# A change to a kernel

A Trainium2 kernel in raw Bass for eight cores. Each change is traced through the code before it is run; then its result is given, and at the end why.

## The inputs

From the reference program:

~~~python
kernel_name = 'mk_prb_d1_jaxref_2048_a9c745'
~~~

The reference program's inputs, by name, type and shape, before any split over the cores:

~~~text
L0_attn_x: float32 [2, 8192, 2048]
L0_attn_Wq: float32 [2048, 2048]
L0_attn_bq: float32 [2048]
L0_attn_Wk: float32 [2048, 512]
L0_attn_bk: float32 [512]
L0_attn_Wv: float32 [2048, 512]
L0_attn_bv: float32 [512]
L0_attn_Wo: float32 [2048, 2048]
L0_attn_bo: float32 [2048]
L0_ffn_wq_gate: int32 [5632, 2048]
L0_ffn_s_gate: float32 [5632]
L0_ffn_wq_up: int32 [5632, 2048]
L0_ffn_s_up: float32 [5632]
L0_ffn_wq_down: int32 [2048, 5632]
L0_ffn_s_down: float32 [2048]
~~~

## The kernel

This version passes the check below. Parts that the changes do not touch are left out, as marked.

~~~python
import collections
import contextlib
import math
import numpy as np
import concourse.bass as bass
import concourse.mybir as mybir
from concourse.bass_utils import run_bass_kernel_spmd
F32 = mybir.dt.float32
BF16 = mybir.dt.bfloat16
U8 = mybir.dt.uint8
AF = mybir.ActivationFunctionType
ALU = mybir.AluOpType
AX = mybir.AxisListType
T = 8192
D = 2048
OWN = 2048
NCH = 16
NHT = 44
NSLOT = 5
EXPS = 1.0 / math.sqrt(128.0)
LN_EPS = 1e-5
UNITS = [(s, h) for s in range(4) for h in range(16)]
PAIRS = [(u, p) for u, (s, _) in enumerate(UNITS) for p in range(8 * (s + 1))]
PAIR_NO = {up: i for i, up in enumerate(PAIRS)}
RING = [(s, g, j) for s in range(4) for g in range(4) for j in range(s + 1)]
RING_NO = {c: n for n, c in enumerate(RING)}
JOB_MM = {"T": 8, "K": 16, "V": 16, "KN": 4, "CK": 1, "Q": 16, "QN": 4, "CQ": 1, "AT": 4, "WO": 16}
# ... lines 28 to 43 stand in the diff
            big = [x for pair in zip(vs, qs) for x in pair] + qs[4:] + ks
            for t, (_, inside) in zip(nxt, vs + ks):
                inside.append((7, t))
# ... lines 47 to 53 left out
        else:
            big = [x for pair in zip(vs, ks) for x in pair]
# ... lines 56 to 75 left out
def schedule():
    bg = collections.deque((job, collections.deque(inside)) for job, inside in job_order())
    cost = {job: JOB_COST[job[0]] / JOB_MM[job[0]] for job, _ in bg}
    seq = []
    at = [0]
    pending = collections.deque()
    done = set()
    def small(job):
        seq.append(("J", job, 0, JOB_MM[job[0]]))
        done.add(job)
        return JOB_COST[job[0]]
    def step_job(n, i):
        job, inside = bg[0]
# ... lines 89 to 93 left out
        m0 = at[0]
        m1 = min(16, m0 + max(1, n), inside[0][0] if inside else 16)
        seq.append(("J", job, m0, m1))
        at[0] = m1
# ... lines 98 to 103 left out
        while job not in done:
# ... lines 105 to 107 left out
        for n, (job, inside) in enumerate(bg):
# ... lines 109 to 113 left out
    def blocked(units_done):
        if not bg:
# ... lines 116 to 123 stand in the diff
    marker = {0: ("Q", 1, 6), 1: ("Q", 2, 6), 2: ("Q", 3, 6), 3: ("WO", 15, 2)}
# ... lines 125 to 154 left out
    for o in range(16):
        seq.append(("J", ("WO", o, 3), 0, 16))
    return seq
# ... lines 158 to 169 stand in the diff
        _open = _m1 < 16
    if _m0 == 0:
        if JOB_MM[_job[0]] == 16:
            _b = _bank
        elif _open:
            _b = 1 - _bank
        else:
            _b = _bank = 1 - _bank
        JOB_NO[_job] = len(JOB_NO)
        JOB_BANK[_job] = (_b, len(BANK_JOBS[_b]))
        BANK_JOBS[_b].append(_job)
SEQ_END = {it[1]: x for x, it in enumerate(SEQ) if it[0] == "J" and it[3] == JOB_MM[it[1][0]]}
SEQ_AV = {it[1]: x for x, it in enumerate(SEQ) if it[0] == "AV"}
WO_LIST = [j for j in JOB_NO if j[0] == "WO"]
WO_NO = {j: n for n, j in enumerate(WO_LIST)}
ROPE_LIST = [j for j in sorted(SEQ_END, key=SEQ_END.get) if j[0] in ("K", "Q")]
ROPE_NO = {j: n for n, j in enumerate(ROPE_LIST)}
WOW_NO = {(o, 0): o for o in range(16)}
WOW_NO.update({(o, 1): 16 + o for o in range(16)})
def wow_buf(k):
# ... lines 190 to 196 stand in the diff
def seq_columns():
    total, at = 0, []
    for it in SEQ:
# ... lines 200 to 202 left out
        elif it[0] == "AV":
            total += 1032
        elif it[0] == "J":
# ... lines 206 to 220 stand in the diff
    took = {"T": 0.7, "V": 0.7, "KN": 1.0, "CK": 0.3, "QN": 0.8, "CQ": 0.3, "AT": 0.55, "WO": 0.8,
            "K": 0.1}
    begins = [c / 2300.0 for c in SEQ_COLS]
# ... lines 224 to 245 left out
    order = []
# ... lines 247 to 250 left out
        item, us, earliest = c[2].pop(0)
# ... lines 252 to 255 left out
    for x, it in enumerate(SEQ):
# ... lines 257 to 260 left out
        if us:
            while chains:
# ... lines 263 to 265 left out
                    break
# ... lines 267 to 278 stand in the diff
            x1 = starts[("T", a + 1, 0)]
            chains.append([begins[x1] - 0.5, x1, [(("ST", a + 2, k), 0.62 if k < 3 else 1.0, 0.0)
                                                  for k in range(4)]])
        elif kind in ("K", "Q"):
            x1 = rope_until[x]
            chains.append([begins[x1] - 0.3, x1, [(("RO", it[1], k), t, ends[x] + 1.2)
                                                  for k, t in enumerate((0.7, 0.7, 0.7, 0.8, 0.5))]])
    for c in list(chains):
        while c in chains:
# ... lines 288 to 293 stand in the diff
    x_own = nc.dram_tensor("x_ownT", [16, 128, OWN], F32, kind="ExternalInput").ap()
    wq = nc.dram_tensor("wq_t", [128, 16, 2048], F32, kind="ExternalInput").ap()
# ... lines 296 to 302 left out
    ktab_in = nc.dram_tensor("ktab", [16, 128, 1024], F32, kind="ExternalInput").ap()
# ... lines 304 to 306 left out
    kt_scr = nc.dram_tensor("kt_scr", [4, 128, T], BF16, kind="Internal").ap()
    v_scr = nc.dram_tensor("v_scr", [4, 128, 64, 129], BF16, kind="Internal").ap()
# ... lines 309 to 314 stand in the diff
        return nc.alloc_sbuf_tensor_at(name, shape, dt, offset=off).ap()
    top = [16896]
    def take(name, shape, dt):
        size = int(np.prod(shape[1:])) * {F32: 4, BF16: 2, U8: 1}[dt]
        ap = at(name, top[0], shape, dt)
        top[0] += (size + 31) & ~31
        return ap
# ... lines 322 to 325 left out
    xb = [take(f"xb{i}", [128, D], F32) for i in range(2)]
    ktab = take("ktab_s", [128, 1024], F32)
    kb = [take(f"kb{i}", [128, 512], F32) for i in range(2)]
    R2 = top[0]
    xoT = take("xoT", [128, 16, 512], BF16)
    wqb = [take(f"wqb{i}", [128, 2048], BF16) for i in range(2)]
    xnb = [take(f"xnb{i}", [128, D], BF16) for i in range(2)]
    R3 = top[0]
    kring = [take(f"kring{i}", [128, 2048], BF16) for i in range(NSLOT)]
# ... lines 335 to 344 stand in the diff
    qtab = take("qtab_s", [128, 1024], F32)
    R3_END = top[0]
# ... lines 347 to 356 left out
    mv = [take(f"mv{i}", [128, 2], F32) for i in range(2)]
    rstd = [take(f"rstd{i}", [128, 1], F32) for i in range(2)]
# ... lines 359 to 364 left out
    mkb = take("mkb", [128, 4], F32)
# ... lines 366 to 371 stand in the diff
    ccol = take("ccol", [128, 16], F32)
    assert top[0] <= 229376, top[0]
    xe = [at(f"xe{i}", R3 + 8192 * i, [128, D], F32) for i in range(4)]
# ... lines 375 to 380 stand in the diff
    WOB = [R1 + 71680, R1 + 75776, R3, R3 + 4096 * NSLOT]
    wob = [at(f"wob{i}", WOB[i], [128, 2048], BF16) for i in range(4)]
    xt = [at(f"xt{i}", R1 + 81920 + 2048 * i, [128, 512], F32) for i in range(3)]
    gu = at("gu", R1, [128, NHT, 1024], BF16)
    xnf = at("xnf", R2, [128, 16, 1024], BF16)
# ... lines 386 to 401 left out
    with contextlib.ExitStack() as stack:
        def sem(name):
            return stack.enter_context(nc.semaphore(name))
# ... lines 405 to 407 left out
        s_vones = sem("v_ones")
        s_wst = [sem(f"wkv_ld{i}") for i in range(6)]
        s_wkv = sem("wkv_cast")
        s_x_ld = [sem(f"x_ld{i}") for i in range(2)]
# ... lines 412 to 426 stand in the diff
        s_dgk = sem("k_max_diag")
# ... lines 428 to 431 left out
        s_cc = sem("c_ready")
# ... lines 433 to 439 stand in the diff
        s_m = sem("p_masked")
        s_av = sem("av_pair")
# ... lines 442 to 448 stand in the diff
        s_g_ld = [sem(f"g_ld{i}") for i in range(2)]
# ... lines 450 to 459 left out
        s_dm = sem("d_mm")
# ... lines 461 to 485 stand in the diff
            if 2 <= j < 6:
                e.wait_ge(s_xe_ld[j - 2], 16)
            else:
# ... lines 489 to 502 stand in the diff
                e.dma_start(out=out[m % 16][:, c0:c0 + 512], in_=dst[tc][:]
                            ).then_inc(s_out[tc], 16)
            e.dma_start(out=xb[0][:], in_=x_in[0:128, :]).then_inc(s_x_ld[0], 16)
            e.dma_start(out=idm_f[:], in_=idm_in[:, :]).then_inc(s_id, 16)
            def load_wkv(i):
                src = wv if i < 4 else wk
                e.dma_start(out=wst[i][:], in_=src[:, 2048 * (i % 4):2048 * (i % 4 + 1)]
                            ).then_inc(s_wst[i % 6], 16)
# ... lines 511 to 542 stand in the diff
                            if v >= 3:
                                job_evicted(e, WO_LIST[v - 3])
                            elif v == 2:
                                roped(e, "Q", 3, 15)
                            else:
                                roped(e, "K", 15, 3)
# ... lines 549 to 587 stand in the diff
                            e.dma_start(out=ft_scr[h][:, s * 512:(s + 1) * 512],
                                        in_=fstg[a % 2][:]).then_inc(s_fst[a % 2], 16)
                            if a == 47:
                                e.wait_ge(s_fst[0], 384)
                                e.wait_ge(s_fst[1], 384)
                                job_done(e, ("K", 15, 3))
                                e.dma_start(out=feat[2][:, :, :], in_=ft_pv[:, :, 1024:1536]
                                            ).then_inc(s_feat[2], 16)
                        elif kind == "WO":
                            w = WO_NO[job]
# ... lines 598 to 617 stand in the diff
                                ).then_inc(s_ring[n % NSLOT], 16)
                    e.dma_start(out=vring[n % NSLOT][:, :, :],
                                in_=v_scr[g][:, 16 * j:16 * j + 16, :]
                                ).then_inc(s_ring[n % NSLOT], 16)
# ... lines 622 to 652 left out
            store_out(31, 1)
# ... lines 654 to 666 stand in the diff
                    s, h = UNITS[u]
                    em = 2 * p - 16 * s
                    if em >= 0:
                        if em % 4 == 2:
                            if i >= 4:
                                e.wait_ge(s_av, i - 3)
# ... lines 673 to 680 left out
                elif it[0] == "J" and it[3] == JOB_MM[it[1][0]]:
# ... lines 682 to 687 stand in the diff
                            e.dma_start(out=wqb[0][:], in_=wq[:, 0]).then_inc(s_wq_ld[0], 16)
                            e.dma_start(out=wqb[1][:], in_=wq[:, 1]).then_inc(s_wq_ld[1], 16)
                        job_evicted(e, *[("T", 4 * a + t, hf) for t in range(4) for hf in range(2)])
                        if a % 4 == 0 and a:
                            job_done(e, ("Q", a // 4 - 1, 15))
                            e.wait_ge(s_xost, 16 * (a // 4))
# ... lines 694 to 696 left out
                            in_=xnT[a % 2].rearrange("p a (t c) -> p a t c", t=4)[:, :, :, 0:32]
# ... lines 698 to 707 stand in the diff
                            load_wo(1)
                    elif kind == "CQ":
                        e.wait_ge(s_crt, 4 * a + b + 1)
                        if a:
# ... lines 712 to 728 stand in the diff
                count[0] += 1
                ins.then_inc(s_seq, 1)
            def settle(e):
                e.wait_ge(s_seq, count[0])
# ... lines 733 to 740 left out
            def ln_stats(j, k):
# ... lines 742 to 747 stand in the diff
                    settle(e)
                    e.bn_aggr(out=mv[i][:], in_=stats[i].rearrange("p a c -> p (a c)")
                              ).then_inc(s_var, 1)
            def ln_norm(j):
                i = j % 2
                e.wait_ge(s_rstd, j + 1)
                if j >= 2:
                    job_done(e, ("T", j - 2, 1))
                e.tensor_scalar(out=xnb[i][:], in0=xbuf[j][:], scalar1=mv[i][:, 0:1],
                                scalar2=rstd[i][:], op0=ALU.subtract,
                                op1=ALU.mult).then_inc(s_xn, 1)
            def cast_gate_up(n):
# ... lines 760 to 766 left out
                e.tensor_scalar(out=wub[pp][:], in0=wu8[pp][:], scalar1=-128.0, scalar2=None,
                                op0=ALU.add).then_inc(s_uc, 1)
            def cast_down(m):
# ... lines 770 to 772 left out
                e.tensor_scalar(out=wdb[m % 2][:], in0=wd8[m % 2][:], scalar1=-128.0,
                                scalar2=None, op0=ALU.add).then_inc(s_dc, 1)
            for k in range(4):
# ... lines 776 to 782 stand in the diff
                tab = ktab if kind == "K" else qtab
                n = 4 * a + b
                dest = ktst[n % 2][:] if kind == "K" else qt[:, b * 512:(b + 1) * 512]
                if k == 0:
                    if b == 0 and kind == "K":
                        e.wait_ge(s_ktab, 16 * (a + 1))
# ... lines 789 to 817 left out
            for item in VORDER:
# ... lines 819 to 828 left out
                if it[0] == "AV":
# ... lines 830 to 842 left out
                    continue
# ... lines 844 to 850 stand in the diff
                        job_done(e, ("K", r - 2, 3))
                        e.wait_ge(s_own, r - 1)
                    job_done(e, job)
                    e.tensor_copy(out=xnT[r % 2][:, 8 * b:8 * b + 8,
                                                 (j % 4) * 128:(j % 4 + 1) * 128],
                                  in_=BKH[bank].rearrange("p (a c) -> p a c", a=8)
                                  ).then_inc(free, 1)
# ... lines 858 to 923 left out
            for F in range(2):
# ... lines 925 to 943 left out
                for m in range(16 * F, 16 * F + 16):
# ... lines 945 to 948 left out
                    for tc in range(2):
# ... lines 950 to 953 left out
                        e.scalar_tensor_tensor(out=dst[tc][:], in0=BK[2 * (m % 4) + tc],
                                               scalar=sds[:, m % 16:m % 16 + 1], in1=acc[tc][:],
                                               op0=ALU.mult, op1=ALU.add).then_inc(s_dev, 1)
        def scalar_program(e):
            def root(j):
                e.wait_ge(s_var, j + 1)
                e.activation(out=lnv[:], in_=mv[j % 2][:, 1:2], func=AF.Ln, bias=eps_c[:]
                             ).then_inc(s_lnv, 1)
# ... lines 962 to 978 stand in the diff
                    e.activation(out=cln[:], in_=csq[n % 2][:], func=AF.Ln).then_inc(s_cln, 1)
# ... lines 980 to 982 left out
                    e.activation(out=croot[:], in_=cln[:], func=AF.Exp, scale=0.5,
                                 bias=cb_c[:]).then_inc(s_crt, 1)
                if it[0] == "S":
# ... lines 986 to 991 left out
                    e.wait_ge(s_s, i + 1)
                    if i >= 4:
                        e.wait_ge(s_av, i - 3)
                    e.activation(out=ptb[i % 4][:, :, c0:512], in_=SB[i % 2][:, :, c0:512],
                                 func=AF.Exp, scale=EXPS, bias=ccol[:, h:h + 1]).then_inc(s_p, 1)
# ... lines 997 to 1003 stand in the diff
                        if n == 0:
# ... lines 1005 to 1008 left out
                        e.activation(out=kb[n % 2][:], in_=BK[bank], func=AF.Identity,
                                     bias=bias).then_inc(free, 1)
                    elif kind == "T" and on_scalar(job):
                        r = a // 4
                        if r >= 2 and a % 4 == 0:
                            job_done(e, ("K", r - 2, 3))
                            e.wait_ge(s_own, r - 1)
                        job_done(e, job)
                        e.activation(out=xnT[r % 2][:, 8 * b:8 * b + 8,
# ... lines 1018 to 1039 stand in the diff
                    e.wait_ge(s_g, 2 * n + tc + 1)
                    if n >= 2:
                        e.wait_ge(s_gu, 2 * (n - 2) + tc + 1)
                    e.activation(out=fgo[2 * (n % 2) + tc][:], in_=BK[4 * (n % 2) + tc],
                                 func=AF.Silu, scale=sgs[:, ht:ht + 1]).then_inc(s_gs, 1)
        def tensor_program(e):
# ... lines 1046 to 1075 left out
            for x, it in enumerate(SEQ):
                if it[0] == "S":
# ... lines 1078 to 1082 left out
                    if p == 0:
                        roped(e, "Q", s, h)
                    if p % 8 == 0 and h % 4 == 0:
# ... lines 1086 to 1091 stand in the diff
                                      lhsT=kring[n % NSLOT][:, kt * 128:(kt + 1) * 128],
                                      rhs=qt[:, h * 512 + c0:(h + 1) * 512], start=True, stop=True)
                    mm.then_inc(s_s, 1)
# ... lines 1095 to 1119 left out
                else:
# ... lines 1121 to 1126 left out
                    if m0 == 0:
# ... lines 1128 to 1136 left out
                        elif kind == "CK":
# ... lines 1138 to 1144 stand in the diff
                            e.wait_ge(s_qsq, 16 * a + 4 * b + 4)
                        elif kind == "CQ":
                            e.wait_ge(s_dgq, 4 * a + b + 1)
                        elif kind == "AT":
# ... lines 1149 to 1155 stand in the diff
                                job_evicted(e, *[("AT", u, 0) for u in range(48, 64)])
                    for m in range(m0, m1):
# ... lines 1158 to 1180 left out
                        elif kind == "CQ":
                            mm = e.matmul(out=BK[bank][:, 0:4], lhsT=ones4[:], rhs=dgq[:],
# ... lines 1183 to 1189 stand in the diff
                                             in_=attb[a % 2][:, m * 128:(m + 1) * 128],
                                             identity=ident_bf[:])
                        else:
                            wb = wow_buf(WOW_NO[(a, 0 if b < 3 else 1)])[0]
# ... lines 1194 to 1240 left out
    wq = np.asarray(L0_attn_Wq, dtype=np.float32)
# ... lines 1242 to 1277 left out
        ktab = np.stack([_rope_tables(perm[512 * r:512 * (r + 1)]) for r in range(16)])
# ... lines 1279 to 1303 left out
~~~

## The check

Each version is built for the chip and then run in the instruction-level simulator with its race detector on. The run must end, and the outputs must be finite and agree with the reference within bounds. A version can fail by a data race, a semaphore race, a deadlock, NaN or inf, wrong values, a read of memory that it has not written, or a refusal by the build. The simulator fills memory that was never written with NaN and refuses most reads of bytes that still belong to an earlier tile. The race detector takes semaphore waits and drains, with what follows from them, as order. Queue order serves between TensorE's matmuls and transposes, except in the row-tile case below; on another engine it does not order a compute instruction's write after an earlier compute instruction's read, whatever the distance. It also counts as data races, when nothing orders them, two engines on one PSUM bank and 32-partition quadrant, reads included; two matmuls from different row tiles of one tiling mode into one bank and quadrant; and two Pool instructions in which different Q7 cores both read or both write the same 16 partitions, the cores being counted from each operand's start partition. A wait on an engine's compute instruction covers its earlier compute instructions. Most reads of SBUF or PSUM bytes last written under another tensor's name are refused, padding included.

## Change 1, to the kernel above

~~~diff
--- before.py
+++ after.py
@@ -28,16 +28,21 @@
 JOB_COST = {"T": 2.5, "K": 16, "V": 16, "KN": 4, "CK": 1, "Q": 16, "QN": 4, "CQ": 1, "AT": 1.2, "WO": 16}
 def job_order():
     jobs = []
-    for r in range(NCH):
+    for r in range(1, NCH):
         nxt = [("T", 4 * (r + 1) + i // 2, i % 2) for i in range(8)] if r + 1 < NCH else []
         vs = [(("V", r, i), []) for i in range(4)]
         ks = [(("K", r, i), []) for i in range(4)]
-        if r == 0:
-            big = vs + ks
-            for i in range(3):
-                vs[i][1].extend([(3, ("T", i + 1, 0)), (9, ("T", i + 1, 1))])
-            for i in range(4):
-                ks[i][1].extend([(4, nxt[2 * i]), (10, nxt[2 * i + 1])])
+        if r == 1:
+            big = vs[0:3] + ks[0:1] + vs[3:4] + ks[1:4]
+            for i in range(2):
+                vs[i][1].extend([(3, ("T", 6 + i, 0)), (9, ("T", 6 + i, 1))])
+            vs[2][1].append((7, nxt[0]))
+            ks[0][1].append((7, nxt[1]))
+            ks[0][1].append((13, ("KN", 0, 0)))
+            vs[3][1].append((7, nxt[2]))
+            ks[1][1].extend([(4, nxt[3]), (10, nxt[4])])
+            ks[2][1].extend([(4, nxt[5]), (10, nxt[6])])
+            ks[3][1].append((7, nxt[7]))
         elif r % 4 == 0:
             s = r // 4 - 1
             qs = [(("Q", s, h), []) for h in range(16)]
@@ -116,8 +121,26 @@
             return True
         job = bg[0][0]
         return job[0] == "Q" and job[1] > 0 and (job[1] - 1) * 16 + job[2] >= units_done
-    small(("T", 0, 0))
-    small(("T", 0, 1))
+    def part(kind, i, m0, m1):
+        seq.append(("J", (kind, 0, i), m0, m1))
+        if m1 == 16:
+            done.add((kind, 0, i))
+    for t in range(4):
+        small(("T", t, 0))
+        small(("T", t, 1))
+        if t < 3:
+            for i in range(t + 1):
+                part("V", i, 4 * t if i < t else 0, 4 * t + 4)
+    for i in range(4):
+        part("V", i, 12 if i < 3 else 0, 16)
+    for q in range(4):
+        if q == 2:
+            small(("T", 4, 0))
+            small(("T", 4, 1))
+        for i in range(4):
+            part("K", i, 4 * q, 4 * q + 4)
+            if q == 3 and i < 2:
+                small(("T", 5, i))
     flush(("CQ", 0, 0), -1)
     seq.append(("S", 0))
     seq.append(("S", 1))
@@ -158,12 +181,19 @@
 SEQ = schedule()
 JOB_NO = {}
 JOB_BANK = {}
-BANK_JOBS = ([], [])
+BANK_JOBS = tuple([] for _ in range(8))
 _bank, _open = 0, False
 for _it in SEQ:
     if _it[0] != "J":
         continue
     _job, _m0, _m1 = _it[1:]
+    if _job[0] in ("K", "V") and _job[1] == 0:
+        if _m0 == 0:
+            _b = 2 + (_job[2] if _job[0] == "V" else (4 + _job[2]) % 6)
+            JOB_NO[_job] = len(JOB_NO)
+            JOB_BANK[_job] = (_b, len(BANK_JOBS[_b]))
+            BANK_JOBS[_b].append(_job)
+        continue
     if JOB_MM[_job[0]] == 16:
         if _m0 == 0:
             _bank = 1 - _bank
@@ -190,7 +220,7 @@
     if k < 16:
         return k % 2, k // 2
     b = (k - 14) % 4
-    return b, (k - 16) // 4 + (8 if b < 2 else 0)
+    return b, (k - 16) // 4
 def ring_last_pair(n):
     s, g, j = RING[n]
     return PAIR_NO[(16 * s + 4 * g + 3, 8 * j + 7)]
@@ -206,15 +236,7 @@
             total += (it[3] - it[2]) * (512 if JOB_MM[it[1][0]] == 16 else 128)
     return at
 SEQ_COLS = seq_columns()
-def ring_trigger():
-    at = {}
-    for n, (s, g, j) in enumerate(RING):
-        x = SEQ_END[("K", 4 * j + 3, 3)]
-        if n >= NSLOT:
-            x = max(x, SEQ_AV[ring_last_pair(n - NSLOT)])
-        at.setdefault(x, []).append(n)
-    return at
-RING_AT = ring_trigger()
+NORM_ACT = 20
 def on_scalar(job):
     return (job[0] == "V" and job[1] < 4) or (job[0] == "T" and job[1] < 16 and job[2] == 1)
 def vector_order():
@@ -267,12 +289,12 @@
                 step(min(late or fit, key=lambda c: c[0]))
             now = max(now, ends[x]) + us
             order.append(("U", x))
-        if it[0] == "J" and it[1] == ("T", 0, 1) and it[3] == 8:
-            order.extend([("ST", 1, k) for k in range(4)] + [("LN", 1)])
+        if it[0] == "J" and it[1] == ("T", 0, 0) and it[3] == 8:
+            order.extend([("ST", 1, k) for k in range(4)])
         if it[0] != "J" or it[3] != JOB_MM[it[1][0]]:
             continue
         kind, a, b = it[1]
-        if kind == "T" and b == 0 and 2 <= a + 1 < 64:
+        if kind == "T" and b == 0 and NORM_ACT <= a + 1 < 64:
             x1 = starts[("T", a + 1, 0)]
             chains.append([begins[x1] - 0.5, x1, [(("LN", a + 1), 1.4, ends[x])]])
         elif kind == "T" and b == 1 and a + 2 < 64:
@@ -288,6 +310,45 @@
             step(c)
     return order
 VORDER = vector_order()
+def places_behind_vector():
+    stores, loads, waiting = {}, {}, []
+    for item in VORDER:
+        if item[0] == "RO" and item[2] == 3 and item[1][0] == "K" or item[0] == "LN":
+            waiting.append(item)
+        elif item[0] == "U":
+            for what in waiting:
+                if what[0] == "RO":
+                    stores[what[1]] = max(item[1], SEQ_END[what[1]])
+                elif what[1] + 2 < 64:
+                    loads[what[1] + 2] = max(item[1], SEQ_END[("T", what[1] - 1, 0)])
+            waiting = []
+    for j in range(8, NORM_ACT + 2):
+        loads[j] = SEQ_END[("T", j - 3, 0)]
+    return stores, loads
+K_STORE, X_LOAD = places_behind_vector()
+X_AT = {}
+for _j in sorted(X_LOAD):
+    X_AT.setdefault(X_LOAD[_j], []).append(_j)
+K_AT = {}
+for _job in sorted(K_STORE, key=ROPE_NO.get):
+    K_AT.setdefault(K_STORE[_job], []).append(_job)
+RING_AHEAD = 81920
+def ring_trigger():
+    at = {}
+    first_use = {RING_NO[(s, h // 4, p // 8)]: i for i, (u, p) in reversed(list(enumerate(PAIRS)))
+                 for s, h in [UNITS[u]]}
+    seq_s = {it[1]: x for x, it in enumerate(SEQ) if it[0] == "S"}
+    for n, (s, g, j) in enumerate(RING):
+        x = K_STORE[("K", 4 * j + 3, 3)]
+        if n >= NSLOT:
+            x = max(x, SEQ_AV[ring_last_pair(n - NSLOT)])
+        need = seq_s[first_use[n]]
+        while SEQ_COLS[x + 1] < SEQ_COLS[need] - RING_AHEAD:
+            x += 1
+        at.setdefault(x, []).append(n)
+    assert all(x > SEQ_END[("Q", 0, 15)] for x, ns in at.items() if NSLOT - 1 in ns)
+    return at
+RING_AT = ring_trigger()
 def build_program():
     nc = bass.Bass("TRN2", target_bir_lowering=False)
     x_in = nc.dram_tensor("x_perm", [T, D], F32, kind="ExternalInput").ap()
@@ -309,6 +370,8 @@
     xo_scr = nc.dram_tensor("xo_scr", [16, 128, OWN], BF16, kind="Internal").ap()
     ft_scr = nc.dram_tensor("ft_scr", [16, 128, OWN], BF16, kind="Internal").ap()
     acc_scr = nc.dram_tensor("acc_scr", [16, 128, OWN], F32, kind="Internal").ap()
+    wq_scr = nc.dram_tensor("wq_scr", [128, 16, 2048], BF16, kind="Internal").ap()
+    wo_scr = nc.dram_tensor("wo_scr", [128, 16, 2048], BF16, kind="Internal").ap()
     xo_pv = xo_scr.rearrange("a p c -> p a c")
     ft_pv = ft_scr.rearrange("a p c -> p a c")
     def at(name, off, shape, dt):
@@ -335,10 +398,12 @@
     vring = [take(f"vring{i}", [128, 16, 129], BF16) for i in range(NSLOT)]
     qt = take("qt", [128, 16 * 512], BF16)
     ptb = [take(f"ptb{i}", [128, 2, 512], BF16) for i in range(4)]
+    AT0 = top[0]
     attb = [take(f"attb{i}", [128, 512], BF16) for i in range(2)]
     fstg = [take(f"fstg{i}", [128, 512], BF16) for i in range(2)]
     ktst = [take(f"ktst{i}", [128, 512], BF16) for i in range(2)]
     vst = [take(f"vst{i}", [128, 4, 129], BF16) for i in range(2)]
+    vstx = [at(f"vstx{i}", AT0 + 2048 * i, [128, 4, 129], BF16) for i in range(2)]
     t1 = take("t1", [128, 512], F32)
     rb = take("rb", [128, 512], F32)
     sqb = [take(f"sqb{i}", [128, 512], BF16) for i in range(4)]
@@ -366,6 +431,9 @@
     csq = [take(f"csq{i}", [128, 4], F32) for i in range(2)]
     cln = take("cln", [128, 4], F32)
     croot = take("croot", [128, 4], F32)
+    negm = take("negm", [128, 1], F32)
+    warm = take("warm", [128, 1], F32)
+    nmr = take("nmr", [128, 1], F32)
     lnv = take("lnv", [128, 1], F32)
     eps_c = take("eps_c", [128, 1], F32)
     cb_c = take("cb_c", [128, 1], F32)
@@ -375,6 +443,8 @@
     idm_f = at("idm_f", R3 + 32768, [128, 256], F32)
     WST = [QT, QT + 8192, QT + 16384, R2, R2 + 8192, R2 + 16384, QT, QT + 8192]
     wst = [at(f"wst{i}", WST[i], [128, 2048], F32) for i in range(8)]
+    wq0 = [wqb[0], wqb[1], at("wq0_2", R3 + 4096 * (NSLOT - 1), [128, 2048], BF16),
+           at("wq0_3", R3 + 4096 * NSLOT + 4128 * (NSLOT - 1), [128, 2048], BF16)]
     xbuf = [xb[0], xb[1]] + xe + [xb[j % 2] for j in range(6, 64)]
     feat = [at(f"feat{i}", R1 + 16384 * i, [128, 16, 512], BF16) for i in range(4)]
     ost = [at(f"ost{i}", R1 + 65536 + 2048 * i, [128, 512], F32) for i in range(3)]
@@ -412,15 +482,21 @@
         s_xe_ld = [sem(f"xe_ld{i}") for i in range(4)]
         s_ktab = sem("ktab_ld")
         s_qtab = sem("qtab_ld")
-        s_wq_ld = [sem(f"wq_ld{i}") for i in range(2)]
+        s_wq_ld = [sem(f"wq_ld{i}") for i in range(4)]
+        s_wqb_ld = [sem(f"wq_bf_ld{i}") for i in range(2)]
+        s_wob_ld = [sem(f"wo_bf_ld{i}") for i in range(4)]
+        s_wqst = [sem(f"wq_st{i}") for i in range(4)]
+        s_wost = [sem(f"wo_st{i}") for i in range(2)]
         s_ring = [sem(f"ring_ld{i}") for i in range(NSLOT)]
         s_var = sem("variance")
         s_lnv = sem("ln_variance")
+        s_negm = sem("negative_mean")
         s_rstd = sem("rstd")
+        s_nmr = sem("negative_mean_rstd")
         s_xn = sem("xn")
         s_seq = sem("vector_order")
-        s_bgmm = [sem(f"bg_mm{i}") for i in range(2)]
-        s_bgev = [sem(f"bg_free{i}") for i in range(2)]
+        s_bgmm = [sem(f"bg_mm{i}") for i in range(8)]
+        s_bgev = [sem(f"bg_free{i}") for i in range(8)]
         s_rope = sem("roped")
         s_ksq = sem("k_squares")
         s_qsq = sem("q_squares")
@@ -433,7 +509,7 @@
         s_own = sem("own_copied")
         s_kst = [sem(f"k_st{i}") for i in range(2)]
         s_vst = [sem(f"v_st{i}") for i in range(2)]
-        s_vst0 = [sem(f"v_st_first{i}") for i in range(2)]
+        s_vst0 = [sem(f"v_st_first{i}") for i in range(4)]
         s_xost = sem("own_st")
         s_s = sem("scores")
         s_p = sem("p_ready")
@@ -442,7 +518,7 @@
         s_att = sem("att_ready")
         s_fst = [sem(f"feat_st{i}") for i in range(2)]
         s_feat = [sem(f"feat_ld{i}") for i in range(3)]
-        s_wo_ld = [sem(f"wo_ld{i}") for i in range(4)]
+        s_wo_ld = [sem(f"wo_ld{i}") for i in range(2)]
         s_xt = [sem(f"xt_ld{i}") for i in range(3)]
         s_ost = [sem(f"acc_st{i}") for i in range(3)]
         s_xnf = sem("xnf_ld")
@@ -461,25 +537,29 @@
         s_dev = sem("d_evicted")
         s_out = [sem(f"out_st{i}") for i in range(2)]
         def bank_of(job):
-            return 6 + JOB_BANK[job][0]
+            b = JOB_BANK[job][0]
+            return 6 + b if b < 2 else b - 2
         def job_done(e, job):
             b, k = JOB_BANK[job]
             e.wait_ge(s_bgmm[b], k + 1)
         def roped(e, *job):
             e.wait_ge(s_rope, ROPE_NO[job] + 1)
         def job_evicted(e, *jobs):
-            for b in range(2):
+            for b in range(8):
                 n = max([JOB_BANK[j][1] + 1 for j in jobs if JOB_BANK[j][0] == b], default=0)
                 if n:
                     e.wait_ge(s_bgev[b], n)
         def store_v(e, a, b):
             job_evicted(e, ("V", a, b))
             e.dma_start(out=v_scr[:, :, 4 * a + b, :].rearrange("g p c -> p g c"),
-                        in_=vst[b % 2][:, :, :]).then_inc((s_vst if a else s_vst0)[b % 2], 16)
+                        in_=v_buffer(a, b)[:, :, :]
+                        ).then_inc(s_vst[b % 2] if a else s_vst0[b], 16)
+        def v_buffer(a, b):
+            return vstx[b - 2] if a == 0 and b >= 2 else vst[b % 2]
         def v_buffer_free(e, a, b):
             n = 4 * a + b
-            if 2 <= n < 6:
-                e.wait_ge(s_vst0[b % 2], 16 * (n // 2))
+            if 4 <= n < 6:
+                e.wait_ge(s_vst0[b % 2], 16)
             elif n >= 6:
                 e.wait_ge(s_vst[b % 2], 16 * ((n - 4) // 2))
         def x_loaded(e, j):
@@ -489,14 +569,25 @@
                 e.wait_ge(s_x_ld[j % 2], 16 if j < 2 else 16 * ((j - 6) // 2 + 2))
         def kv_stored(e, g, r):
             e.wait_ge(s_kst[g % 2], 16 * (2 * r + g // 2 + 1))
-            for i in range(2):
-                e.wait_ge(s_vst0[i], 32)
-                if r:
+            for i in range(4):
+                e.wait_ge(s_vst0[i], 16)
+            if r:
+                for i in range(2):
                     e.wait_ge(s_vst[i], 32 * r)
         LAST_JOBS = sorted(JOB_NO, key=JOB_NO.get)[-2:]
         NPAIR = len(PAIRS)
         EARLY = PAIR_NO[(59, 31)]
         def sync_program(e):
+            def load_wo(k):
+                b, o = wow_buf(k)[0], k % 16
+                if k < 18:
+                    e.wait_ge(s_wost[o % 2], 16 * (o // 2 + 1))
+                else:
+                    e.wait_ge(s_wost[0], 128)
+                    e.wait_ge(s_wost[1], 128)
+                e.dma_start(out=wob[b][:], in_=wo_scr[:, o]).then_inc(s_wob_ld[b], 16)
+            def load_wq(n):
+                e.dma_start(out=wqb[n % 2][:], in_=wq_scr[:, n % 16]).then_inc(s_wqb_ld[n % 2], 16)
             def store_out(m, tc):
                 c0 = m // 16 * 1024 + tc * 512
                 e.wait_ge(s_dev, 2 * m + tc + 1)
@@ -511,32 +602,34 @@
             def load_x(j):
                 e.dma_start(out=xbuf[j][:], in_=x_in[128 * j:128 * (j + 1), :]).then_inc(
                     s_xe_ld[j - 2] if 2 <= j < 6 else s_x_ld[j % 2], 16)
-            for i in range(4):
+            for i in range(3):
                 load_wkv(i)
-            for j in range(1, 4):
-                load_x(j)
+                load_x(i + 1)
+            load_wkv(3)
             load_wkv(4)
             load_wkv(5)
+            load_x(4)
             e.dma_start(out=cst[:], in_=cst_in[:, :]).then_inc(s_const, 16)
+            e.wait_ge(s_wkv, 1)
+            load_wkv(6)
+            load_x(5)
+            e.wait_ge(s_wkv, 2)
+            load_wkv(7)
             e.dma_start(out=ktab[:], in_=ktab_in[0]).then_inc(s_ktab, 16)
-            for i in range(6, 8):
-                e.wait_ge(s_wkv, i - 5)
-                load_wkv(i)
-            load_x(4)
-            load_x(5)
             for j in range(6, 8):
                 e.wait_ge(s_xn, j - 5)
                 load_x(j)
             e.dma_start(out=qtab[:], in_=qtab_in[0]).then_inc(s_qtab, 16)
             for x, it in enumerate(SEQ):
+                for j in X_AT.get(x, ()):
+                    e.wait_ge(s_xn, j - 1)
+                    load_x(j)
                 if it[0] == "J":
                     job, m0, m1 = it[1:]
                     kind, a, b = job
-                    if m1 == JOB_MM["T"] and kind == "T" and b == 0 and 8 <= a + 3 < 64:
-                        e.wait_ge(s_xn, a + 2)
-                        e.dma_start(out=xb[(a + 1) % 2][:],
-                                    in_=x_in[(a + 3) * 128:(a + 4) * 128, :]
-                                    ).then_inc(s_x_ld[(a + 1) % 2], 16)
+                    if m0 == 0 and kind == "Q" and a == 0:
+                        e.wait_ge(s_wq_ld[b % 4], 16 * (b // 4 + 1))
+                        e.dma_start(out=wq_scr[:, b], in_=wq0[b % 4][:]).then_inc(s_wqst[b % 4], 16)
                     if m0 == 0 and kind == "WO":
                         w = WO_NO[job]
                         for v in range(3) if w == 0 else [w + 2] if w + 2 < 64 else []:
@@ -549,39 +642,34 @@
                             o, st = WO_LIST[v][1:]
                             e.dma_start(out=xt[v % 3][:], in_=x_own[o][:, st * 512:(st + 1) * 512]
                                         ).then_inc(s_xt[v % 3], 16)
+                    if m1 == JOB_MM[kind] and kind == "Q" and 15 <= 16 * a + b < 62:
+                        job_done(e, job)
+                        if (a, b) == (0, 15):
+                            for i in range(4):
+                                e.wait_ge(s_wqst[i], 64)
+                            load_wq(16)
+                        load_wq(16 * a + b + 2)
+                    if m1 == JOB_MM[kind] and kind == "WO" and (b == 3 or (b == 2 and a >= 14)):
+                        k = a + (20 if b == 3 else 4)
+                        if k < 32:
+                            job_done(e, job)
+                            load_wo(k)
                     if m1 == JOB_MM[kind]:
-                        if kind == "K":
-                            n = 4 * a + b
-                            roped(e, "K", a, b)
-                            e.dma_start(out=kt_scr[b][:, a * 512:(a + 1) * 512],
-                                        in_=ktst[n % 2][:]).then_inc(s_kst[n % 2], 16)
-                            if b == 3 and a + 1 < NCH:
-                                e.dma_start(out=ktab[:], in_=ktab_in[a + 1]).then_inc(s_ktab, 16)
-                        elif kind == "V":
+                        if kind == "V":
                             if a:
                                 store_v(e, a, b)
-                        elif kind == "KN" and a % 4 == 3:
-                            s = a // 4
-                            roped(e, "K", a, 3)
-                            e.wait_ge(s_own, a + 1)
-                            e.dma_start(out=xo_pv[:, :, s * 512:(s + 1) * 512],
-                                        in_=xoT[:, :, :]).then_inc(s_xost, 16)
-                            if s == 3:
-                                for i in range(2):
-                                    e.wait_ge(s_fst[0], 128 * (i + 1))
-                                    e.wait_ge(s_fst[1], 128 * (i + 1))
-                                    e.dma_start(out=feat[i][:, :, :],
-                                                in_=ft_pv[:, :, i * 512:(i + 1) * 512]
-                                                ).then_inc(s_feat[i], 16)
+                        elif kind == "Q" and a == 3 and b in (2, 5):
+                            i = b // 3
+                            job_evicted(e, ("KN", 15, 0))
+                            e.wait_ge(s_own, 16)
+                            e.wait_ge(s_fst[0], 128 * (i + 1))
+                            e.wait_ge(s_fst[1], 128 * (i + 1))
+                            e.dma_start(out=feat[i][:, :, :], in_=ft_pv[:, :, i * 512:(i + 1) * 512]
+                                        ).then_inc(s_feat[i], 16)
                         elif kind == "Q" and b == 15:
                             if a < 3:
                                 roped(e, "Q", a, 15)
                                 e.dma_start(out=qtab[:], in_=qtab_in[a + 1]).then_inc(s_qtab, 16)
-                            else:
-                                job_done(e, job)
-                                e.wait_ge(s_xost, 64)
-                                e.dma_start(out=xnf[:, :, :], in_=xo_pv[:, :, 0:1024]
-                                            ).then_inc(s_xnf, 16)
                         elif kind == "AT" and a < 48:
                             job_evicted(e, job)
                             s, h = UNITS[a]
@@ -598,20 +686,37 @@
                             job_evicted(e, job)
                             e.dma_start(out=acc_scr[a][:, b * 512:(b + 1) * 512],
                                         in_=ost[w % 3][:]).then_inc(s_ost[w % 3], 16)
+                            if (a, b) == (2, 0):
+                                e.wait_ge(s_xost, 64)
+                                e.dma_start(out=xnf[:, :, :], in_=xo_pv[:, :, 0:1024]
+                                            ).then_inc(s_xnf, 16)
                 if it == ("AV", EARLY):
-                    e.wait_ge(s_s, EARLY + 1)
+                    e.wait_ge(s_av, EARLY + 1)
+                    load_wo(16)
+                    load_wo(17)
                     e.dma_start(out=wg8[0][:], in_=wg_d[:, 0]).then_inc(s_g_ld[0], 16)
                     e.dma_start(out=wu8[0][:], in_=wu_d[:, 0]).then_inc(s_u_ld[0], 16)
                 elif it[0] == "F":
                     e.wait_ge(s_av, NPAIR)
                     e.dma_start(out=wg8[1][:], in_=wg_d[:, 1]).then_inc(s_g_ld[1], 16)
                     e.dma_start(out=wu8[1][:], in_=wu_d[:, 1]).then_inc(s_u_ld[1], 16)
+                for kind, a, b in K_AT.get(x, ()):
+                    n = 4 * a + b
+                    roped(e, "K", a, b)
+                    e.dma_start(out=kt_scr[b][:, a * 512:(a + 1) * 512],
+                                in_=ktst[n % 2][:]).then_inc(s_kst[n % 2], 16)
+                    if b == 3 and a + 1 < NCH:
+                        e.dma_start(out=ktab[:], in_=ktab_in[a + 1]).then_inc(s_ktab, 16)
                 for n in RING_AT.get(x, ()):
                     s, g, j = RING[n]
                     if n >= NSLOT:
                         e.wait_ge(s_av, ring_last_pair(n - NSLOT) + 1)
                     else:
                         e.wait_ge(s_prep, 2)
+                    if n == NSLOT - 1:
+                        job_done(e, ("Q", 0, 15))
+                        e.wait_ge(s_wqst[2], 64)
+                        e.wait_ge(s_wqst[3], 64)
                     kv_stored(e, g, 4 * j + 3)
                     e.dma_start(out=kring[n % NSLOT][:],
                                 in_=kt_scr[g][:, j * 2048:(j + 1) * 2048]
@@ -654,13 +759,18 @@
             e.wait_ge(s_out[0], 512)
             e.wait_ge(s_out[1], 512)
         def gpsimd_program(e):
-            for i in range(2):
-                e.memset(vst[i][:, :, 128:129], 1.0).then_inc(s_vones, 1)
+            for v in vst + vstx:
+                e.memset(v[:, :, 128:129], 1.0).then_inc(s_vones, 1)
             masked = 0
             def load_wo(k):
                 b = wow_buf(k)[0]
                 e.dma_start(out=wob[b][:], in_=wo[:, k % 16]).then_inc(s_wo_ld[b], 16)
             for x, it in enumerate(SEQ):
+                if it[0] == "J" and it[2] == 0:
+                    kind, a, b = it[1]
+                    if kind == "WO" and b == 0:
+                        e.wait_ge(s_wo_ld[a % 2], 16 * (a // 2 + 1))
+                        e.dma_start(out=wo_scr[:, a], in_=wob[a % 2][:]).then_inc(s_wost[a % 2], 16)
                 if it[0] == "S":
                     i = it[1]
                     u, p = PAIRS[i]
@@ -682,6 +792,10 @@
                     kind, a, b = it[1]
                     if kind == "V" and a == 0:
                         store_v(e, a, b)
+                    elif kind == "V" and a == 1 and b == 1:
+                        e.wait_ge(s_xn, 5)
+                        e.dma_start(out=wq0[2][:], in_=wq[:, 2]).then_inc(s_wq_ld[2], 16)
+                        e.dma_start(out=wq0[3][:], in_=wq[:, 3]).then_inc(s_wq_ld[3], 16)
                     elif kind == "K" and b == 3:
                         if a == 0:
                             e.wait_ge(s_wkv, 8)
@@ -698,10 +812,15 @@
                         ).then_inc(s_own, 1)
                     elif kind == "Q":
                         q = 16 * a + b
-                        if q + 2 < 64:
-                            job_done(e, it[1])
-                            e.dma_start(out=wqb[q % 2][:], in_=wq[:, (q + 2) % 16]
-                                        ).then_inc(s_wq_ld[q % 2], 16)
+                        if 1 <= q and q + 3 < 16:
+                            job_done(e, ("Q", 0, q - 1))
+                            e.wait_ge(s_wqst[(q - 1) % 4], 16 * ((q - 1) // 4 + 1))
+                            e.dma_start(out=wq0[(q - 1) % 4][:], in_=wq[:, q + 3]
+                                        ).then_inc(s_wq_ld[(q - 1) % 4], 16)
+                        if b == 13:
+                            e.wait_ge(s_own, 4 * a + 4)
+                            e.dma_start(out=xo_pv[:, :, a * 512:(a + 1) * 512],
+                                        in_=xoT[:, :, :]).then_inc(s_xost, 16)
                         if q == 48:
                             e.wait_ge(s_xn, 64)
                             load_wo(0)
@@ -712,17 +831,10 @@
                             e.wait_ge(s_p, PAIR_NO[(16 * (a - 1) + 4 * b + 3, 8 * a - 1)] + 1)
                         e.tensor_scalar(out=ccol[:, 4 * b:4 * b + 4], in0=croot[:], scalar1=-1.0,
                                         scalar2=None, op0=ALU.mult).then_inc(s_cc, 1)
-                    elif kind == "WO" and b >= 2:
-                        k = WOW_NO[(a, b - 2)] + (2 if a + 2 < 16 and b == 2 else 4)
-                        if k < 32:
-                            job_done(e, it[1])
-                            load_wo(k)
-                elif it == ("AV", EARLY):
-                    e.wait_ge(s_av, EARLY + 1)
-                    load_wo(16)
-                    load_wo(17)
-            e.wait_ge(s_out[0], 512)
-            e.wait_ge(s_out[1], 512)
+                    elif kind == "WO" and b == 2 and a + 2 < 16:
+                        job_done(e, it[1])
+                        e.wait_ge(s_wost[a % 2], 16 * (a // 2 + 1))
+                        load_wo(a + 2)
         def vector_program(e):
             count = [0]
             def mark(ins):
@@ -742,6 +854,8 @@
                 i = j % 2
                 if k == 0:
                     x_loaded(e, j)
+                    if j >= 2:
+                        e.wait_ge(s_xn, j - 1)
                 st = e.bn_stats(out=stats[i][:, k, :], in_=xbuf[j][:, 512 * k:512 * (k + 1)])
                 if k == 3:
                     mark(st)
@@ -776,7 +890,6 @@
                 ln_stats(0, k)
             e.wait_ge(s_id, 16)
             e.tensor_copy(out=ident_bf[:], in_=idm_f[:, 0:128]).then_inc(s_prep, 1)
-            ln_norm(0)
             def rope(job, k):
                 kind, a, b = job
                 src = kb[ROPE_NO[job] % 2]
@@ -844,7 +957,7 @@
                 job = it[1]
                 kind, a, b = job
                 bank = bank_of(job)
-                free = s_bgev[bank - 6]
+                free = s_bgev[JOB_BANK[job][0]]
                 if kind == "T":
                     j, r = a, a // 4
                     if r >= 2 and j % 4 == 0 and b == 0:
@@ -962,17 +1075,38 @@
                 e.wait_ge(s_lnv, j + 1)
                 e.activation(out=rstd[j % 2][:], in_=lnv[:], func=AF.Exp, scale=-0.5
                              ).then_inc(s_rstd, 1)
+            def root_norm(j):
+                i = j % 2
+                e.wait_ge(s_var, j + 1)
+                e.activation(out=negm[:], in_=mv[i][:, 0:1], func=AF.Identity, scale=-1.0
+                             ).then_inc(s_negm, 1)
+                root(j)
+                e.wait_ge(s_rstd, j + 1)
+                e.wait_ge(s_negm, j + 1)
+                e.activation(out=nmr[:], in_=negm[:], func=AF.Identity, scale=rstd[i][:]
+                             ).then_inc(s_nmr, 1)
+                e.wait_ge(s_nmr, j + 1)
+                x_loaded(e, j)
+                if j >= 2:
+                    job_done(e, ("T", j - 2, 1))
+                e.activation(out=xnb[i][:], in_=xbuf[j][:], func=AF.Identity, scale=rstd[i][:],
+                             bias=nmr[:]).then_inc(s_xn, 1)
             def cast_wkv(i):
                 e.wait_ge(s_wst[i % 6], 16 * (i // 6 + 1))
                 dest = wvb if i < 4 else wkb
                 e.activation(out=dest[:, 2048 * (i % 4):2048 * (i % 4 + 1)], in_=wst[i][:],
                              func=AF.Identity).then_inc(s_wkv, 1)
-            root(0)
+            e.wait_ge(s_seq, 1)
+            e.activation(out=warm[:], in_=eps_c[:], func=AF.Ln)
+            root_norm(0)
             cast_wkv(0)
             for x, it in enumerate(SEQ):
                 if it[0] == "J" and it[2] == 0 and it[1][0] == "T" and it[1][2] == 0 \
-                        and 2 <= it[1][1] + 1 < 64:
-                    root(it[1][1] + 1)
+                        and 5 <= it[1][1] + 1 < 64:
+                    if it[1][1] + 1 < NORM_ACT:
+                        root_norm(it[1][1] + 1)
+                    else:
+                        root(it[1][1] + 1)
                 if it[0] == "J" and it[3] == JOB_MM[it[1][0]] and it[1][0] == "CQ":
                     n = 4 * it[1][1] + it[1][2]
                     job_evicted(e, it[1])
@@ -997,7 +1131,7 @@
                 elif it[0] == "J" and it[3] == JOB_MM[it[1][0]]:
                     kind, a, b = job = it[1]
                     bank = bank_of(job)
-                    free = s_bgev[bank - 6]
+                    free = s_bgev[JOB_BANK[job][0]]
                     if kind in ("K", "Q"):
                         n = ROPE_NO[job]
                         bias = bks[:, b:b + 1] if kind == "K" else bqs[:, b:b + 1]
@@ -1018,22 +1152,26 @@
                                                     (a % 4) * 128:(a % 4 + 1) * 128],
                                      in_=BKH[bank].rearrange("p (a c) -> p a c", a=8),
                                      func=AF.Identity).then_inc(free, 1)
-                        if a == 0:
-                            for i in range(1, 4):
-                                cast_wkv(i)
-                            root(1)
+                        if a < 3:
+                            root_norm(a + 1)
+                            cast_wkv(a + 1)
+                        elif a == 3:
+                            cast_wkv(4)
+                            cast_wkv(5)
+                        elif a == 4:
+                            cast_wkv(7)
                     elif kind == "V" and on_scalar(job):
                         n = 4 * a + b
                         if n == 0:
-                            e.wait_ge(s_vones, 2)
+                            e.wait_ge(s_vones, 4)
                         v_buffer_free(e, a, b)
                         job_done(e, job)
-                        e.activation(out=vst[b % 2][:, :, 0:128],
+                        e.activation(out=v_buffer(a, b)[:, :, 0:128],
                                      in_=BK[bank].rearrange("p (g c) -> p g c", g=4),
                                      func=AF.Identity).then_inc(free, 1)
-                        if a == 0 and b >= 2:
-                            cast_wkv(2 * b)
-                            cast_wkv(2 * b + 1)
+                        if a == 0 and b == 3:
+                            root_norm(4)
+                            cast_wkv(6)
             for n in range(2 * NHT):
                 ht = n % NHT
                 for tc in range(2):
@@ -1086,6 +1224,8 @@
                         e.wait_ge(s_ring[n % NSLOT], 32 * (n // NSLOT + 1))
                     if i >= 2:
                         e.wait_ge(s_p, i - 1)
+                    else:
+                        job_evicted(e, *[(kd, 0, j) for kd in ("V", "K") for j in range(4)])
                     for t in range(2):
                         kt = (2 * p + t) % 16
                         mm = e.matmul(out=SB[i % 2][:, t, c0:512],
@@ -1138,7 +1278,10 @@
                             e.wait_ge(s_dgk, 4 * a + 4)
                         elif kind == "Q":
                             q = 16 * a + b
-                            e.wait_ge(s_wq_ld[q % 2], 16 * (q // 2 + 1))
+                            if a == 0:
+                                e.wait_ge(s_wq_ld[b % 4], 16 * (b // 4 + 1))
+                            else:
+                                e.wait_ge(s_wqb_ld[b % 2], 16 * ((q - 16) // 2 + 1))
                             if b == 0:
                                 e.wait_ge(s_own, 4 * (a + 1))
                         elif kind == "QN":
@@ -1149,7 +1292,10 @@
                             e.wait_ge(s_att, a + 1)
                         elif kind == "WO":
                             wb, use = wow_buf(WOW_NO[(a, 0 if b < 3 else 1)])
-                            e.wait_ge(s_wo_ld[wb], 16 * (use + 1))
+                            if b < 3:
+                                e.wait_ge(s_wo_ld[wb], 16 * (use + 1))
+                            else:
+                                e.wait_ge(s_wob_ld[wb], 16 * (use + 1))
                             if a == 0 and b < 3:
                                 e.wait_ge(s_feat[b], 16)
                             if a == 0 and b == 3:
@@ -1183,7 +1329,7 @@
                                           start=True, stop=True)
                         elif kind == "Q":
                             mm = e.matmul(out=BK[bank],
-                                          lhsT=wqb[b % 2][:, m * 128:(m + 1) * 128],
+                                          lhsT=(wqb[b % 2] if a else wq0[b % 4])[:, m * 128:(m + 1) * 128],
                                           rhs=xoT[:, m, :], start=first, stop=last)
                         elif kind == "AT":
                             mm = e.transpose(out=BKH[bank][:, m * 128:(m + 1) * 128],
~~~

### Trace

1. Diff in order.
- `job_order` starts at r=1. `schedule` writes chunk 0 by hand: V in four parts as T0..T3 arrive, K in quarters.
- Chunk-0 K/V move to six more PSUM banks, with `s_bgmm`/`s_bgev` widened to 8.
- `wow_buf` use counts change, and `ring_trigger`, `X_AT` and `K_AT` place DMAs.
- New DRAM copies `wq_scr` and `wo_scr`. New aliases `vstx` and `wq0[2..3]`. New small tiles `negm`, `warm`, `nmr`.
- Sync takes bf16 weight loads and later feat/xnf loads. Pool stores `wo_scr` and `xo_pv`.
- ScalarE normalises tiles 0..19 (`root_norm`). Vector keeps 20..63.
- PE gets new waits for S(0), S(1), Q and WO.

2. Banks. V(0,i) gets b=2..5, PSUM 0..3. K(0,i) gets 2+(4+i)%6 = 6,7,2,3, PSUM 4,5,0,1. `continue` leaves `_bank` and `_open` alone, so T still alternates on 6/7. K(0,2) follows V(0,0) in b=2 with index 1. The PE wait for the previous user of a bank is in left-out lines at `m0 == 0`; nothing printed contradicts it. Each open group has a bank to itself, so no `first_mm` clears another's bits (the Trainium skill's PSUM page: the zero region is one bank). S(0) and S(1) wait on `job_evicted` of all eight jobs before writing banks 0..3, and AV follows them in PE order.

3. Weights for chunk 0. ScalarE casts 0; 1,2,3 after T(0..2,1); 4,5 after T(3,1); 6 after V(0,3); 7 after T(4,1). The order is 0..7, so `s_wkv` counts keep their meaning. V(0,0) is first in every V stage and K(0,0) first in every K quarter. K's last quarter comes after T(4,1) in SEQ, so cast 7 cannot wait on it. wst6 and wst7 overwrite wst0 and wst1 behind `s_wkv` 1 and 2.

4. Can norm and stats wait on each other? `root_norm(5)` stands at the start of T(4,0). It needs ST5, chained after T(3,1) with deadline T(4,0), and ST5 needs `s_xn>=4`, norms 0..3. Norm 4 is at V(0,3), before T(4,0). For tile 12, norm 12 at the start of T(11,0) needs ST12, which needs `s_xn>=11`; norm 10 was at T(9,0). x12 is loaded at the end of T(9,0) behind `s_xn>=11`. The chain moves forward only.

5. Reuse inside `root_norm`. negm(j) is rewritten after `s_nmr>=j`. lnv is rewritten after `s_rstd>=j`. nmr(j) is written while norm j-1 might still read nmr: is that ordered? `e.wait_ge(s_negm, j + 1)` waits on a ScalarE instruction issued after norm j-1, and such a wait covers earlier ones. mv, rewritten by ST(j+2), is protected by `e.wait_ge(s_xn, j - 1)`, which for tile j+2 means norms 0..j done.

6. `s_xn` now has two incrementing engines. LN(20) needs `s_rstd>=21`, issued on ScalarE after norm 19, so increment 20 precedes increment 21. No semaphore race. `warm` reads eps_c after `s_seq>=1`; the first mark is in left-out lines, and ln of a finite eps is finite if that mark is the eps memset.

7. `vstx`. qt is 16384 bytes and ptb 8192, so wst2 ends exactly at AT0. vstx0 takes AT0..AT0+1032, over attb0 and 8 bytes of attb1; vstx1 does the same over fstg. The ones column is memset under the name vstx, ScalarE fills the rest after `s_vones>=4`, and the DMA reads it whole. The later attb and fstg writes follow S, whose ring load waits `s_vst0[0..3]>=16`. `v_buffer_free`: n=4,5 wait first stores of vst0,1; n=6 waits 16 and n=8 waits 32 on `s_vst[0]`. `kv_stored` asks 32r, two stores a round. These agree.

8. `wq0`. wq0_2 is R3+16384..20480, kring4, over xe2 (tile 4). The Pool load waits `s_xn>=5`, so norm 4 and its stats are done. wq0_3 is R3+36992..41088, vring4, beyond xe3 (ends 32768) and idm_f (ends 33792). Reuse: q=1 loads row 4 into slot 0 after Q(0,0) and `s_wqst[0]>=16`; q=12 loads row 15 after Q(0,11) and `s_wqst[3]>=48`. Ring slot 4 is first filled after Q(0,15) and `s_wqst[2],[3]>=64`, and both tensors are fully rewritten under their own names.

9. Q rows 16..63. After Q(0,15) sync waits all four stores at 64 and loads n=16 and 17; Q(q) then loads q+2, ending at 63. PE waits `16*((q-16)//2+1)`: q=16 gives 16, q=62 gives 384, matching 24 loads a buffer. wq_scr and wqb are both bf16, so the sync queue does no cast; the Trainium skill's DMA page limits casts to GpSimd, where the fp32 reads of wq remain.

10. WO. Pool stores row a at WO(a,0), and load a+2 waits that store and WO(a,2). Sync loads k=16,17 into wob2,3 (kring0, vring0) at EARLY. RING 35 = (3,2,3) is the last in slot 0, its last pair being (59,31), and `s_av>=EARLY+1` covers it. k=18 goes to wob0 after WO(14,2), k=22 to wob0 after WO(2,3), which used 18. Uses are 0,1,2,3 on each `s_wob_ld`. At WO(14,2) sync waits `s_wost[1]>=128`, which needs Pool at WO(15,0). Could Pool need a later sync DMA there? Its row-15 load was issued at WO(13,2), and ring loads run slots ahead, so no cycle is visible.

11. Moved DMAs. xo_pv is stored at Q(a,13); the next own copy comes in K(4a+4,3), after all Q(a), and waits for `s_xost`. xnf covers xoT, wqb and xnb; it is issued after WO(2,0) is evicted and `s_xost>=64`, so after Q(3,15) and T(63). feat0 and feat1 overwrite wvb and wkb after `job_evicted` of KN(15,0), and PE order puts all K and V before it. Q(3,5) is blocked until more than 37 units are done, so the 32 stores it waits on are already issued.

12. `K_AT` stores come after the rope's place in VORDER and `X_AT` loads after LN's. Sync waiting for rope Q(0,15): the x loads vector needs before that rope have earlier places. K(4,1) needs this rope before its eviction, and x24 only follows LN(22), so no circle. LN(20)..LN(61) give loads 22..63, and the explicit loop gives 8..21.

13. Growth is three padded words, 96 bytes; the total cannot be formed from the printed lines.

14. No fault follows from any step. The riskiest access is the Pool DMA into wq0_2 over tile 4's xe buffer, closed by `e.wait_ge(s_xn, 5)` and, on the way back, by `e.wait_ge(s_wqst[2], 64)`. The remaining risk is a cyclic wait in the new queue placements or an unseen KN/bank line. The forecast is a pass.

Verdict before the run: it passes the check (chance of passing: 80 in 100).

### Result

The version passed the check. It also gave the right result on a Trainium2 chip.

## Why change 1 passed

A near version deadlocked:

~~~text
DeadlockException: Deadlock detected!
simulate(): machine quiescent with 5 timeline(s) still parked — deadlock:
  Core 0: SP waits for an instruction of its own.
  Core 0: SP is stuck at I-353 (EventSemaphore, just before kernel.py:649): wq_st3 (Sem132) is 48 and must be >= 64. SP I-357 (DMACopy, kernel.py:630) would add 16, but comes 4 instructions after this wait, on the same engine.
  Core 0: ACT is stuck at I-9057 (EventSemaphore, just before kernel.py:1112): bg_free1 (Sem156) is 52 and must be >= 53. DVE I-4618 (TensorScalarPtr, kernel.py:1006) would add 1, but comes 14 instructions after I-4604, where DVE is stuck; 195 more instructions would add to it.
[cut]
~~~

From that version to this one:

~~~diff
--- before.py
+++ after.py
@@ -587,4 +587,6 @@
                     e.wait_ge(s_wost[1], 128)
                 e.dma_start(out=wob[b][:], in_=wo_scr[:, o]).then_inc(s_wob_ld[b], 16)
+            def load_wq(n):
+                e.dma_start(out=wqb[n % 2][:], in_=wq_scr[:, n % 16]).then_inc(s_wqb_ld[n % 2], 16)
             def store_out(m, tc):
                 c0 = m // 16 * 1024 + tc * 512
@@ -641,12 +643,11 @@
                             e.dma_start(out=xt[v % 3][:], in_=x_own[o][:, st * 512:(st + 1) * 512]
                                         ).then_inc(s_xt[v % 3], 16)
-                    if m1 == JOB_MM[kind] and kind == "Q" and 16 <= 16 * a + b + 2 < 64:
-                        n = 16 * a + b + 2
-                        if n < 18:
+                    if m1 == JOB_MM[kind] and kind == "Q" and 15 <= 16 * a + b < 62:
+                        job_done(e, job)
+                        if (a, b) == (0, 15):
                             for i in range(4):
                                 e.wait_ge(s_wqst[i], 64)
-                        job_done(e, job)
-                        e.dma_start(out=wqb[n % 2][:], in_=wq_scr[:, n % 16]
-                                    ).then_inc(s_wqb_ld[n % 2], 16)
+                            load_wq(16)
+                        load_wq(16 * a + b + 2)
                     if m1 == JOB_MM[kind] and kind == "WO" and (b == 3 or (b == 2 and a >= 14)):
                         k = a + (20 if b == 3 else 4)
~~~

The wait most easily misplaced is the one on the `wq_scr` stores. Row b is stored by SP itself when `Q(0,b)` begins (`if m0 == 0 and kind == "Q" and a == 0`). Rows 3, 7, 11 and 15 increment `s_wqst[3]`, so 64 exists only after SP has issued row 15's store, at the start of `Q(0,15)`.

The near version loaded row n = q + 2 after each Q. Its first load, n = 16, came at the end of `Q(0,14)`, behind `e.wait_ge(s_wqst[i], 64)` for all four. Only three stores on `s_wqst[3]` had been issued, which is the message's 48 at I-353. The missing 16 is I-357, four instructions later on SP: after the PE wait and the row-16 load come the wait on `s_wq_ld[3]` and the row-15 store. SP waited for itself; the other engines' stalls, ACT on DVE among them, likely follow.

Here `15 <= 16 * a + b < 62` and `if (a, b) == (0, 15)` put the wait after that store, and `load_wq(16)` catches up before `load_wq(17)`. The other SP wait on `s_wqst[2]` and `s_wqst[3]` at 64, before ring load 4, is kept late by `assert all(x > SEQ_END[("Q", 0, 15)] ...)`. The rule comes from the code and message: a queue must issue the DMA before it waits for its increment.

The trace in hindsight. The forecast was right. Step 9 came nearest: it placed the 64-waits and both loads after `Q(0,15)` and recounted to 384 for q = 62, or 24 loads a buffer. It never set those waits against SP's own row-15 store at the start of `Q(0,15)`, and step 8 omitted the assertion that guards the ring wait. Step 2's bank waits, step 11's claim that `feat` covers `wvb` and `wkb`, and step 13's total rested on left-out lines; step 10's "ring loads run slots ahead" and step 12's "no circle" were partly guesses. The passing run settles that no cyclic wait arises and that the space suffices.

To carry over. When a change makes one queue both store a scratch copy and wait for all its stores before reloading, find where that queue issues the last store in its own program order and check that the wait comes after it.
